# A change to a kernel

A Trainium2 kernel in raw Bass. Each change is traced through the code before it is run; then its result is given, and at the end why.

## The inputs

From the reference program:

~~~python
kernel_name = 'mk_adaln_attn_ffn_d1_seqx_r4_13d50c'
~~~

The reference program's inputs, by name, type and shape:

~~~text
x: float32 [2, 1024, 256]
cond_1024: float32 [2, 256]
mask_SxS_bk0: bool [1024, 1024]
L0_cond_score_w: float32 [256, 1]
L0_cond_score_b: float32 [1]
L0_attn_rms_w: float32 [256]
L0_attn_in_proj: float32 [256, 1024]
L0_attn_conv_w: float32 [512, 4]
L0_attn_conv_b: float32 [512]
L0_attn_x_proj: float32 [512, 48]
L0_attn_dt_w: float32 [16, 512]
L0_attn_dt_b: float32 [512]
L0_attn_A_log: float32 [512, 16]
L0_attn_D: float32 [512]
L0_attn_out_proj: float32 [512, 256]
L0_cond2_Wq: float32 [256, 256]
L0_cond2_Wk: float32 [256, 256]
L0_cond2_Wv: float32 [256, 256]
L0_cond2_Wt: float32 [256, 256]
L0_cond2_Wo: float32 [256, 256]
L0_ffn_w1_w: float32 [1024, 256]
L0_ffn_w1_s: float32 [1024]
L0_ffn_w2_w: float32 [1024, 256]
L0_ffn_w2_s: float32 [1024]
L0_ffn_h1_w: float32 [1024, 1024]
L0_ffn_h1_s: float32 [1024]
L0_ffn_h2_w: float32 [1024, 1024]
L0_ffn_h2_s: float32 [1024]
L0_ffn_w3_w: float32 [256, 1024]
L0_ffn_w3_s: float32 [256]
~~~

## The kernel

This version passes the check below. Parts that the changes do not touch are left out, as marked.

~~~python
import numpy as np
import concourse.bass as bass
from concourse import mybir
from concourse.alu_op_type import AluOpType as ALU
from contextlib import ExitStack
F32 = mybir.dt.float32
U8 = mybir.dt.uint8
I32 = mybir.dt.int32
ACT = mybir.ActivationFunctionType
AX = mybir.AxisListType
P = 128
B, S, DM = 2, 1024, 256
DI, NS, DR, KC = 512, 16, 16, 4
NH, HE = 16, 16
HID = 1024
KD = DM // P
CT = DI // P
T = 512
NT = T // P
HALVES = S // T
NCH = B * HALVES
NG = B * S // P
# ... lines 23 to 25 left out
NQ = P // QR
# ... lines 27 to 64 left out
def epilogue_slots(e):
    return slots(LAST_EPILOGUE if e == NCH - 2 else EPILOGUE, e)
def attention_jobs(b):
    return [("A", b, 0), ("G", b, 0), ("A", b, 1), ("G", b, 1)] + [(name, b, 0) for name in ("GT", "M", "RR", "S0", "S1", "PT", "YV", "YT", "VV", "WO")]
def all_slots():
    head = [("F", 0, 0)]
    head += [("T", 0, k) for k in range(KD)] + [("I", 0, m) for m in range(CT)] + [("V", 0, m) for m in range(HEAD_CONV, CT)]
    head += [("X", 0, 0), ("XT", 0, 0)] + [("D", 0, m) for m in range(CT)]
    beside = [[] for _ in range(2 * NCH * NS)]
    for c in range(NCH):
        at = 2 * c * NS
        if c == 0:
            for m in range(CT):
                beside[m // 2] += [("Z", 0, m)]
            beside[4] += [("TP", 0, 0)]
            beside[6] += [("U", 0, 0)]
# ... lines 81 to 83 left out
        if c + 1 < NCH:
            for h, jobs in prologue_slots(c + 1).items():
                beside[at + h] += jobs
    for i, job in enumerate(attention_jobs(0)):
        beside[2 * (NCH - 1) * NS + ATT[i]] += [job]
    for i, job in enumerate(attention_jobs(1)[:2]):
        beside[2 * (NCH - 1) * NS + ATT1[i]] += [job]
    tail = []
    for s, jobs in sorted(epilogue_slots(NCH - 1).items()):
        tail += jobs
    tail += attention_jobs(1)[2:]
    tail += [("W12", 0, 0), ("WT", 0, 0)]
    tail += [("H", 1, 0), ("FL", 0, 0), ("HT", 1, 0), ("H", 2, 0), ("HT", 2, 0)]
    tail += [("W3", 0, 0), ("FB", 0, 0), ("FB", 1, 0)]
    return head, beside, tail
BATCH_STEPS = [f"{x}{i}" for i in range(GB // 2) for x in ("turn_x", "turn_x_out")]
BATCH_STEPS += ["a", "a_out", "g", "g_out", "m", "m_out", "r", "r_out", "s0", "s0_out", "s1", "s1_out"]
BATCH_STEPS += [f"{x}{i}" for i in range(GB // 2) for x in ("v", "v_out")]
TILE_STEPS = ["mask"] + [f"{x}{h}" for h in range(NH) for x in ("row", "add", "max", "neg", "exp", "recip", "norm", "turn", "turn_out", "pv")]
TILE_STEPS += ["o_out", "turn_o", "turn_o_out", "wo", "wo_out", "w12", "w1_out", "w2_out", "silu", "gated", "h1", "h1_out", "gelu1",
               "h2", "h2_out", "gelu2", "w3", "w3_out", "turn_f", "sum"]
HEAD, BESIDE, TAIL = all_slots()
ORDER = HEAD + [job for jobs in BESIDE for job in jobs] + TAIL
# ... lines 107 to 114 stand in the diff
    with ctx:
        def sb(name, shape, dt=F32):
            return ctx.enter_context(nc.sbuf_tensor(name, shape, dt))
        def sem(name):
            return ctx.enter_context(nc.semaphore(name))
        xt = sb("xt", [P, NG, DM])
        x1T = sb("x1T", [P, KD, S])
        wi = sb("wi", [P, KD * 2 * DI])
        wo = sb("wo", [P, CT, DM])
        wx = sb("wx", [P, CT, XW])
        wdt = sb("wdt", [DR + 1, DI])
        aw = sb("aw", [P, 5, KD, DM])
# ... lines 127 to 130 left out
        xr = sb("xr", [P, CT * (T + KC - 1)])
        par = [sb(f"par{i}", [P, 4, CT * T]) for i in range(2)]
        scanmem = sb("scanmem", [P, BSLOTS * BROWS * T + RING * CT * T])
        hc = sb("hc", [P, 2, T])
        xnT = sb("xnT", [P, KD, T])
        yTd = sb("yTd", [P, 2, 2, DI])
        dbc = sb("dbc", [XW, T])
        CTs = sb("CTs", [P, 2, NT, NS])
# ... lines 139 to 146 left out
        fr = sb("fr", [P, 3, B])
# ... lines 148 to 151 left out
        tpD = sb("tpD", [P, KD, B, NH])
        u = sb("u", [P, KD, B * NH])
# ... lines 154 to 164 left out
        ff_silu = sb("ff_silu", [P, KH, B])
# ... lines 166 to 171 left out
        sel_head, sel_w12, sel_h = sel[:, 0:NH], sel[:, NH:NH + 2 * NQ], sel[:, NH + 2 * NQ:NH + 2 * NQ + 2 * B]
        sel_batch = sel[:, NH + 2 * NQ + 2 * B:]
# ... lines 174 to 185 left out
        def scaling(n):
            return par[n % 2][:, 1, 0:NT * P].rearrange("p (i t) -> p i t", i=NT)
        win = wi[:, :].rearrange("p (k o) -> p k o", k=KD)
        Bb = scanmem[:, 0:BSLOTS * BROWS * T].rearrange("p (r t) -> p r t", t=T)
        hb = scanmem[:, BSLOTS * BROWS * T:].rearrange("p (r m t) -> p r m t", r=RING, m=CT)
        xr3 = xr[:, :].rearrange("p (m t) -> p m t", m=CT)
        dg = diag[:, :].rearrange("p (m k q) -> p m k q", m=CT, k=KC)
        magrow = x1T[:, 0, :]
        junk = yTd[:, 1, :, :].rearrange("p a b -> p (a b)")
        mrow = x1T[:, 1, 0:S // 4].bitcast(U8)
        wt = par[1][:, 3, S:S + KD * DM].rearrange("p (k o) -> p k o", k=KD)
# ... lines 197 to 202 stand in the diff
        gmask = par[1][:, 2, S:S + S // 4].bitcast(U8)
        gout = par[1][:, 2, S + S // 2:S + S // 2 + DM]
        gf1 = par[1][:, 3, 0:HID].rearrange("p (m t) -> p m t", m=KH)
        gf2 = par[1][:, 3, HID:2 * HID].rearrange("p (m t) -> p m t", m=KH)
        small = yTd[:, 0, :, :]
        go = small[:, 0, 0:DM]
        goT = small[:, 0, DM:2 * DM].rearrange("p (k t) -> p k t", k=KD)
        gz = small[:, 1, 0:DM].rearrange("p (k t) -> p k t", k=KD)
        gf3 = small[:, 1, DM:2 * DM].rearrange("p (k t) -> p k t", k=KD)
        g_row, y_row = sm[:, 0:DM], sm[:, DM:2 * DM]
        row, row3, w3_row = yTd[:, 0, 0, :], yTd[:, 0, 1, 0:DM], yTd[:, 0, 1, DM:2 * DM]
        last_slot = scanmem[:, BSLOTS * BROWS * T + (RING - 1) * CT * T:]
# ... lines 215 to 221 left out
        dA = ctx.enter_context(nc.psum_tensor("dA", [P, 2, T], F32))
        hT = ctx.enter_context(nc.psum_tensor("hT", [P, 2, DI], F32))
        yacc = ctx.enter_context(nc.psum_tensor("yacc", [P, 2, DI], F32))
        pp = ctx.enter_context(nc.psum_tensor("pp", [P, 2, 512], F32))
        brow = nc.dram_tensor("brow", [NCH, NS, T], F32, kind="Internal").ap()
        s_vec, s_w, s_aw, s_mrow = sem("vec_in"), sem("w_in"), sem("aw_in"), sem("mrow_in")
        s_x = [sem(f"x_in{i}") for i in range(NCH)]
        s_ff1, s_ff2, s_ff3, s_ffh1, s_ffh2 = (sem(f"ff_in{i}") for i in range(5))
        s_scales, mask_in, gmask_in = sem("scales_in"), sem("mask_in"), sem("general_mask_in")
        bb_in = [sem(f"bb_in{i}") for i in range(BSLOTS)]
        brow_out, out_done, gout_done = sem("brow_out"), sem("out_done"), sem("general_out_done")
        job_full = sem("job_full")
        job_free = [sem("job_free0"), sem("job_free1")]
        da_ready, bx_ready, scan_done = sem("da_ready"), sem("bx_ready"), sem("scan_done")
        hT_ready, mul_done, red_done, mac_done = sem("hT_ready"), sem("mul_done"), sem("red_done"), sem("mac_done")
        carry_done, gated = sem("carry_done"), sem("gated")
        scl_ready, scaling_ready, halo_ready = sem("scl_ready"), sem("scaling_ready"), sem("halo_ready")
        xi_ready, pool_xi_ready, product_tanh_ready = sem("xi_ready"), sem("pool_xi_ready"), sem("product_tanh_ready")
        half_ready, diag_ready = sem("half_ready"), sem("diag_ready")
        conv_ready, conv_tanh_ready = sem("conv_ready"), sem("conv_tanh_ready")
        pool_conv_ready, pool_tanh_ready = sem("pool_conv_ready"), sem("pool_tanh_ready")
        tanh_ready, abs_ready, sp_ready = sem("tanh_ready"), sem("abs_ready"), sem("sp_ready")
        dx_ready = sem("dx_ready")
        ss_dve, ss_act, mag_pe, mag_act, ranked = sem("ss_dve"), sem("ss_act"), sem("mag_pe"), sem("mag_act"), sem("ranked")
        aexp_ready, A_ready, rstd_ready, fe_ready, init_done = (sem(x) for x in ("aexp_ready", "A_ready", "rstd_ready", "fe_ready", "init_done"))
# ... lines 247 to 252 stand in the diff
        def wait_full(eng, job):
            eng.wait_ge(job_full, INDEX[job] + 1)
        def wait_read(eng, job):
            q = INDEX[job]
            eng.wait_ge(job_free[q % 2], q // 2 + 1)
        def bank(job):
            return pp[:, INDEX[job] % 2, :]
        def freed(job):
            return job_free[INDEX[job] % 2]
# ... lines 262 to 280 left out
        def _(sp):
            def load_x(c):
                g = c * NT
                sp.dma_start(xt[:, g:g + NT, :], x[g * P:(g + NT) * P, :].rearrange("(g p) d -> p g d", p=P)).then_inc(s_x[c], 16)
# ... lines 285 to 297 left out
            sp.dma_start(mrow, mask[0:1, :].to_broadcast([P, S])).then_inc(s_mrow, 16)
            for n in range(NCH):
                wait_read(sp, ("X", n, 0))
                sp.dma_start(brow[n], dbc[DR + 1:DR + 1 + NS, :]).then_inc(brow_out, 16)
                sp.wait_ge(brow_out, 16 * (n + 1))
                for j in range(PIECES):
# ... lines 304 to 307 left out
                    src = brow[n:n + 1, j * BROWS:(j + 1) * BROWS, :].to_broadcast([P, BROWS, T])
                    sp.dma_start(Bb[:, slot * BROWS:(slot + 1) * BROWS, :], src).then_inc(bb_in[slot], 16)
            wait_full(sp, ("Z", NCH - 1, 3))
# ... lines 311 to 313 left out
            wait_full(sp, ("O", NCH - 2, 1))
            sp.dma_start(w3_row, w3_s.to_broadcast([P, DM])).then_inc(s_ff3, 16)
            sp.dma_start(H1, fh1.rearrange("(k p) o -> p k o", p=P)).then_inc(s_ffh1, 16)
            sp.wait_ge(hT_ready, NCH * NS * NT)
            for rows_, w in ((scale_w12[0:2 * QR, :], w1_s), (scale_w12[2 * QR:, :], w2_s)):
                for half in range(2):
                    sp.dma_start(rows_[half * QR:(half + 1) * QR, :], w[:, half * 512:(half + 1) * 512].to_broadcast([QR, 512])).then_inc(s_scales, 16)
            for rows_, w in ((scale_h1, h1_s), (scale_h2, h2_s)):
                for half in range(2):
                    sp.dma_start(rows_[half * 2 * QR:(half + 1) * 2 * QR, :], w[:, half * 512:(half + 1) * 512].to_broadcast([2 * QR, 512])).then_inc(s_scales, 16)
            wait_full(sp, ("Y", NCH - 1, 3))
            sp.dma_start(H2, fh2.rearrange("(k p) o -> p k o", p=P)).then_inc(s_ffh2, 16)
# ... lines 326 to 333 stand in the diff
            sp.wait_ge(flag_ready, 1)
            with sp.If(sp.value_load(flag_i[0:1, 0:1], min_val=0, max_val=1)):
                for b in range(B):
                    base = batch_base(b) + len(BATCH_STEPS)
                    for i in range(GB):
                        step(sp, b, "mask", i)
                        sp.dma_start(gmask, mask[i * P:(i + 1) * P, :]).then_inc(gmask_in, 16)
# ... lines 341 to 345 left out
        def _(pe):
            mm = nc.tensor.matmul
            def job_F(job, o):
                pe.wait_ge(s_vec, 32)
                for b in range(B):
                    for k in range(KD):
                        c0 = VEC["cond"][0] + k * B + b
                        last = mm(o[:, b:b + 1], vec[:, c0:c0 + 1].to_broadcast([P, P]), v("score_w")[:, k:k + 1], start=k == 0, stop=k == KD - 1)
                return last
            def job_TP(job, o):
                pe.wait_ge(s_aw, 16 * 7)
                cond = v("cond").rearrange("p (k b) -> p k b", k=KD)
                for m in range(KD):
                    for k in range(KD):
                        last = mm(o[:, m * B:(m + 1) * B], wt[:, k, m * P:(m + 1) * P], cond[:, k, :], start=k == 0, stop=k == KD - 1)
                return last
            def job_U(job, o):
                wait_read(pe, ("TP", 0, 0))
                for k in range(KD):
                    for m in range(KD):
                        last = mm(o[:, k * B * NH:(k + 1) * B * NH], aw[:, 0, m, k * P:(k + 1) * P], tpD[:, m, :, :], start=m == 0, stop=m == KD - 1)
                return last
            def job_T(job, o):
                _, n, k = job
                pe.wait_ge(scaling_ready, NT * (n + 1))
                for i in range(NT):
                    last = mm(o[:, i * P:(i + 1) * P], xt[:, n * NT + i, k * P:(k + 1) * P], scaling(n)[:, i, :], start=True, stop=True)
                return last
            def in_proj(n, o, col):
                wait_read(pe, ("T", n, 1))
                for k in range(KD):
                    last = mm(o, win[:, k, col:col + P], xnT[:, k, :], start=k == 0, stop=k == KD - 1)
                return last
            def job_I(job, o):
                _, n, m = job
                if n == 0 and m == 0:
                    wait_read(pe, ("T", n, 0))
# ... lines 383 to 387 left out
            def job_V(job, o):
                _, n, m = job
                wait_read(pe, ("I", n, m))
# ... lines 391 to 393 left out
                for k in range(KC):
                    last = mm(o, dg[:, m, k, :], xr3[:, m, k:k + T], start=k == 0, stop=k == KC - 1)
                return last
            def job_X(job, o):
                _, n, _ = job
                for m in range(CT):
# ... lines 400 to 405 left out
                    last = mm(o[0:XW, :], wx[:, m, :], xi(n)[:, m, :], start=m == 0, stop=m == CT - 1)
                return last
            def job_XT(job, o):
                _, n, _ = job
                wait_read(pe, ("X", n, 0))
                w = XW
                for i in range(NT):
                    last = nc.tensor.transpose(o[:, i * w:(i + 1) * w], dbc[:, i * P:(i + 1) * P], ident[0:w, 0:w])
                return last
            def job_D(job, o):
                _, n, m = job
                wait_read(pe, ("X", n, 0))
                return mm(o, wdt[:, m * P:(m + 1) * P], dbc[0:DR + 1, :], start=True, stop=True)
            def skip(o, e, i, m, first):
                mm(o[:, m * P:(m + 1) * P], diagD[:, m, :], xi(e)[:, m, i * P:(i + 1) * P], start=first, stop=False, skip_group_check=True)
            def add_turned(o, m, src, last):
                return mm(o[:, m * P:(m + 1) * P], src, ident, start=False, stop=last, is_transpose=True, skip_group_check=True)
# ... lines 423 to 430 stand in the diff
            def job_O(job, o):
                _, e, j = job
                if j:
                    for i in (1, 3):
                        wait_read(pe, ("Y", e, i))
                pe.wait_ge(gated, 2 * (e + 1))
                if e == 0 and j == 0:
                    pe.wait_ge(half_ready, 3)
                for i in range(2):
                    t0 = (j + 2 * i) * P
                    for m in range(CT):
                        last = mm(o[:, i * DM:(i + 1) * DM], dx(e)[:, m, t0:t0 + P], wo[:, m, :], start=m == 0, stop=m == CT - 1)
                return last
            def job_R(job, o):
                _, e, j = job
                wait_read(pe, ("O", e, j))
                for k in range(KD):
                    for i in range(2):
                        g = e * NT + j + 2 * i
                        last = nc.tensor.transpose(o[:, (2 * k + i) * P:(2 * k + i + 1) * P], xt[:, g, k * P:(k + 1) * P], ident)
                return last
            def job_A(job, o):
                _, b, h = job
                for j in range(2):
                    wait_read(pe, ("R", b * HALVES + h, j))
                if b == 0:
                    wait_read(pe, ("U", 0, 0))
                for i in range(NT):
                    for k in range(KD):
                        t0 = h * T + i * P
                        last = mm(o[:, i * NH:(i + 1) * NH], x1T[:, k, t0:t0 + P], u[:, k, b * NH:(b + 1) * NH], start=k == 0, stop=k == KD - 1)
                return last
            def heads_by_rows(o, w, first, tiles):
                for i in range(tiles):
                    q = i % NQ * QR
                    last = mm(o[q:q + QR, 0:DM], w[:, i, :], xt[:, first + i, :], start=i < NQ, stop=i + NQ >= tiles, tile_position=(0, q))
                return last
            def features_up(o, src):
                for k in range(KD):
                    last = mm(o[:, k * NH:(k + 1) * NH], src[:, k * P:(k + 1) * P], sel_head, start=True, stop=True)
                return last
            def rows_by_heads(b, o, w):
                for k in range(KD):
                    for i in range(GB):
                        last = mm(o[:, k * NH:(k + 1) * NH], xt[:, b * GB + i, k * P:(k + 1) * P], w[:, i, 0:NH], start=i == 0, stop=i == GB - 1)
                return last
            def weight_by_heads(o, w, src):
                for m in range(KD):
                    for k in range(KD):
                        last = mm(o[:, m * NH:(m + 1) * NH], aw[:, w, k, m * P:(m + 1) * P], src[:, k, :], start=k == 0, stop=k == KD - 1)
# ... lines 481 to 485 left out
            def job_GT(job, o):
                wait_read(pe, ("G", job[1], 1))
                return features_up(o, g_row)
            def job_M(job, o):
                wait_read(pe, ("GT", job[1], 0))
                return weight_by_heads(o, 1, g_sb)
            def job_RR(job, o):
                wait_read(pe, ("M", job[1], 0))
                return weight_by_heads(o, 2, qD)
            def scores(job, o, j):
                wait_read(pe, ("RR", job[1], 0))
# ... lines 497 to 508 left out
            def job_YV(job, o):
                wait_read(pe, ("PT", job[1], 0))
                return heads_by_rows(o, pT, job[1] * GB, GB)
            def job_YT(job, o):
                wait_read(pe, ("YV", job[1], 0))
                return features_up(o, y_row)
            def job_VV(job, o):
                wait_read(pe, ("YT", job[1], 0))
                return weight_by_heads(o, 3, yv)
            def job_WO(job, o):
                wait_read(pe, ("VV", job[1], 0))
                for m in range(KD):
                    for k in range(KD):
                        last = mm(o[:, m:m + 1], aw[:, 4, k, m * P:(m + 1) * P], ov[:, k:k + 1], start=k == 0, stop=k == KD - 1)
                return last
            def turned_back(o, chosen):
                n = chosen.shape[1]
                for c in range(NQ):
                    last = mm(o[:, c * n:(c + 1) * n], row[:, c * P:(c + 1) * P], chosen, start=True, stop=True)
                return last
            def job_W12(job, o):
                wait_read(pe, ("WO", 0, 0))
                wait_read(pe, ("WO", 1, 0))
                pe.wait_ge(s_ff1, 16)
                pe.wait_ge(s_ff2, 16)
                for k in range(KD):
                    for j in range(NQ):
                        w, half = (W1, W2)[j // 2], j % 2
                        last = mm(o[j * QR:(j + 1) * QR, :], z_sb[:, k, :], w[:, k, half * 512:(half + 1) * 512], start=k == 0, stop=k == KD - 1,
                                  tile_position=(0, j * QR))
                return last
            def job_WT(job, o):
                wait_read(pe, ("W12", 0, 0))
# ... lines 542 to 545 left out
            def job_H(job, o):
                layer = job[1]
                wait_read(pe, ("WT", 0, 0) if layer == 1 else ("HT", 1, 0))
                pe.wait_ge(s_ffh1 if layer == 1 else s_ffh2, 16)
                w = H1 if layer == 1 else H2
                for i in range(KH // 2):
                    for j in range(NQ):
                        half, k = j // 2, 2 * i + j % 2
                        last = mm(o[j * QR:(j + 1) * QR, :], ff[:, layer - 1, k, :], w[:, k, half * 512:(half + 1) * 512], start=i == 0, stop=i == KH // 2 - 1,
                                  tile_position=(0, j * QR))
                return last
            def job_HT(job, o):
                wait_read(pe, ("H", job[1], 0))
                return turned_back(o, sel_h)
            def job_W3(job, o):
                wait_read(pe, ("HT", 2, 0))
                pe.wait_ge(s_ff3, 32)
                for i in range(KH // NQ):
                    for j in range(NQ):
                        k = NQ * i + j
                        last = mm(o[j * QR:(j + 1) * QR, 0:DM], ff[:, 0, k, :], W3[:, k, :], start=i == 0, stop=i == KH // NQ - 1, tile_position=(0, j * QR))
                return last
            def job_FB(job, o):
                wait_read(pe, ("W3", 0, 0))
                return mm(o[:, 0:DM], sel_batch[:, job[1]:job[1] + 1].to_broadcast([P, P]), row3, start=True, stop=True)
            jobs = dict(F=job_F, TP=job_TP, U=job_U, T=job_T, I=job_I, Z=job_Z, V=job_V, X=job_X, XT=job_XT, D=job_D, Y=job_Y,
                        O=job_O, R=job_R, A=job_A, G=job_G, GT=job_GT, M=job_M, RR=job_RR, S0=job_S0, S1=job_S1, PT=job_PT, YV=job_YV, YT=job_YT,
                        VV=job_VV, WO=job_WO, W12=job_W12, WT=job_WT, FL=job_FL, H=job_H, HT=job_HT, W3=job_W3, FB=job_FB)
# ... lines 574 to 583 stand in the diff
                    pe.wait_ge(scan_done, CT * (n + 1))
                e = 2 * n + i // 2
                if e >= 1:
                    pe.wait_ge(mac_done if i % 2 else mul_done, e)
                for m in range(CT):
                    last = nc.tensor.transpose(hT[:, i % 2, m * P:(m + 1) * P], hb[:, n % RING, m, i * P:(i + 1) * P], ident)
                last.then_inc(hT_ready, 1)
            def reduce(n, i):
# ... lines 592 to 595 left out
                if s == 0:
# ... lines 597 to 599 left out
                    for m in range(CT):
                        skip(o, c, i, m, m == 0)
                for m in range(CT):
                    last = add_turned(o, m, hc[:, e % 2, m * P:(m + 1) * P], s == NS - 1)
                last.then_inc(red_done, 1)
            run(("F", 0, 0))
            for b in range(B):
# ... lines 607 to 609 left out
                dst = yacc if b == 0 else hT
                for i in range(GB):
                    last = nc.tensor.transpose(dst[:, i // 4, (i % 4) * P:(i % 4 + 1) * P], ss[:, b * GB + i:b * GB + i + 1].to_broadcast([P, P]), ident)
                last.then_inc(mag_pe, 1)
                keep_warm(WARM_HEAD[b])
            for job in HEAD[1:]:
                run(job)
            pe.wait_ge(mag_act, 2)
            for c in range(NCH):
                for s in range(NS):
# ... lines 620 to 622 left out
                        transposes(n - 1, 1)
                    for job in BESIDE[2 * n]:
                        run(job)
                    if n:
                        transposes(n - 1, 2)
                        transposes(n - 1, 3)
                        reduce(n - 1, 0)
# ... lines 630 to 635 stand in the diff
            reduce(n - 1, 0)
            reduce(n - 1, 2)
            for job in TAIL:
                run(job)
                keep_warm(WARM.get(job, 0))
            def general_batch(b):
                def did(ins):
                    ins.then_inc(chain, 1)
                for j in range(GB // 2):
                    step(pe, b, f"turn_x{j}")
                    for k in range(KD):
                        for i in range(2):
                            last = nc.tensor.transpose(pp[:, 0, (2 * k + i) * P:(2 * k + i + 1) * P], xt[:, b * GB + 2 * j + i, k * P:(k + 1) * P], ident)
                    did(last)
                step(pe, b, "a")
                for i in range(GB):
                    for k in range(KD):
                        last = mm(pp[:, 0, i * NH:(i + 1) * NH], x1T[:, k, i * P:(i + 1) * P], u[:, k, b * NH:(b + 1) * NH], start=k == 0, stop=k == KD - 1)
# ... lines 654 to 660 left out
                for j in range(2):
                    step(pe, b, f"s{j}")
                    for k in range(KD):
                        last = mm(pp[0:NH, 0, :], r_sb[:, k, 0, 0:NH], x1T[:, k, j * 512:(j + 1) * 512], start=k == 0, stop=k == KD - 1)
                    did(last)
                for j in range(GB // 2):
                    step(pe, b, f"v{j}")
                    for i in range(2):
                        for k in range(KD):
                            t0 = (2 * j + i) * P
                            last = mm(pp[:, 0, i * DM:(i + 1) * DM], x1T[:, k, t0:t0 + P], aw[:, 3, k, :], start=k == 0, stop=k == KD - 1)
                    did(last)
                with pe.Fori(0, GB) as t:
                    for h in range(NH):
                        step(pe, b, f"row{h}", t)
                        for j in range(2):
                            last = mm(hT[:, j, :], ident[0:NH, h:h + 1].to_broadcast([NH, P]), sm[0:NH, j * 512:(j + 1) * 512], start=True, stop=True)
# ... lines 678 to 683 left out
                        for i in range(GB):
                            last = mm(dA[:, 0, h * HE:(h + 1) * HE], gpT[:, i, :], gv[:, i, h * HE:(h + 1) * HE], start=i == 0, stop=i == GB - 1)
# ... lines 686 to 690 left out
                    def layer(dst, w, src, outs_, ins_):
                        for m in range(outs_):
                            for k in range(ins_):
                                last = mm(dst(m), w[:, k, m * P:(m + 1) * P], src[:, k, :], start=k == 0, stop=k == ins_ - 1)
# ... lines 695 to 717 left out
            with pe.If(pe.value_load(flag_i[0:1, 0:1], min_val=0, max_val=1)):
                pe.wait_ge(out_done, 16 * 2 * B)
# ... lines 720 to 722 left out
        def _(act):
# ... lines 724 to 727 left out
            def ev_U(job, o):
                return A(u[:, :, :], o[:, 0:KD * B * NH].rearrange("p (k j) -> p k j", k=KD), ACT.Copy)
            def ev_T(job, o):
                _, n, k = job
                if n:
                    wait_full(act, ("Z", n - 1, 3))
                return A(xnT[:, k, :], o, ACT.Copy, scale=v("rms_w")[:, k:k + 1])
            def ev_I(job, o):
                _, n, m = job
                if m == 0:
# ... lines 738 to 741 left out
                    if n % HALVES == 0:
# ... lines 743 to 746 left out
                        A(xr3[:, :, 0:KC - 1], zero[:, :, :], ACT.Copy).then_inc(halo_ready, 1)
                    else:
                        wait_full(act, ("V", n - 1, 3))
                        wait_read(act, ("I", n - 1, 3))
                        wait_read(act, ("I", n - 1, 2))
                        A(xr3[:, :, 0:KC - 1], xr3[:, :, T:T + KC - 1], ACT.Copy).then_inc(halo_ready, 1)
                    act.wait_ge(halo_ready, n + 1)
                return A(xr3[:, m, KC - 1:], o, ACT.Copy)
            def ev_V(job, o):
                _, n, m = job
                if n >= 2:
                    wait_full(act, ("Y", n - 2, 3))
# ... lines 759 to 764 left out
            def ev_X(job, o):
                _, n, _ = job
                if n:
                    wait_full(act, ("D", n - 1, 3))
                    act.wait_ge(brow_out, 16 * n)
                return A(dbc[:, :], o[0:XW, :], ACT.Identity, bias=v("dt_one")[0:XW, :])
            def ev_XT(job, o):
# ... lines 772 to 775 left out
                return A(CTs[:, n % 2, :, :], o[:, 0:NT * w].rearrange("p (i w) -> p i w", i=NT)[:, :, DR + 1 + NS:w], ACT.Copy)
# ... lines 777 to 782 left out
            def ev_Z(job, o):
                _, n, m = job
                if n >= 2:
                    wait_read(act, ("Y", n - 2, 3))
                    wait_read(act, ("Y", n - 2, 1))
# ... lines 788 to 790 left out
            def ev_D(job, o):
# ... lines 792 to 799 left out
            def ev_R(job, o):
                _, e, j = job
                if e == HALVES:
                    wait_full(act, ("S1", 0, 0))
# ... lines 804 to 806 left out
                return A(dst, o.rearrange("p (k i t) -> p k i t", k=KD, i=2), ACT.Copy)
            def ev_A(job, o):
# ... lines 809 to 811 left out
                return A(a_sb[:, h * NT:(h + 1) * NT, 0:NH], o[:, 0:NT * NH].rearrange("p (i h) -> p i h", i=NT), ACT.Copy)
            def ev_GT(job, o):
                return A(g_sb[:, :, :], o[:, 0:KD * NH].rearrange("p (k h) -> p k h", k=KD), ACT.Copy)
            def ev_RR(job, o):
                src = o[:, 0:KD * NH].rearrange("p (k h) -> p k h", k=KD)
                return A(r_sb[:, :, :, 0:NH], src[:, :, None, :].to_broadcast([P, KD, NQ, NH]), ACT.Copy, scale=HE ** -0.5)
            def softmax(b):
                act.wait_ge(mx_ready, b + 1)
                A(sm[:, :], sm[:, :], ACT.Exp, bias=st[:, 1:2], accum_out=st[:, 2:3]).then_inc(p_ready, 1)
            def ev_PT(job, o):
                return A(pT[:, :, 0:NH], o[:, 0:GB * NH].rearrange("p (i h) -> p i h", i=GB), ACT.Copy)
            def ev_YV(job, o):
                act.wait_ge(recip_ready, job[1] + 1)
                return A(y_row, o[:, 0:DM], ACT.Copy, scale=st[:, 3:4])
            def ev_YT(job, o):
# ... lines 827 to 836 stand in the diff
                if name == "D" and n and i == 0:
                    exp_ln_table()
                if name == "D":
                    softplus(n, i)
# ... lines 841 to 851 stand in the diff
                if g % NT == 0 or (g < GB and g % NT == 1):
                    act.wait_ge(s_x[g // NT], 16)
                A(hb[:, 0, g % CT, 0:DM], xt[:, g, :], ACT.Square, accum_out=ss[:, g:g + 1]).then_inc(ss_act, 1)
            for i, g in enumerate(range(1, GB, 2)):
                if i:
                    act.wait_ge(ss_act, i)
                square(g)
            wait_read(act, ("F", 0, 0))
            A(fr[:, 1, :], fr[:, 0, :], ACT.Exp, scale=-1.0).then_inc(fe_ready, 1)
            def rstd(b):
# ... lines 862 to 866 left out
                own.mark(A(lnv[:, gs], ss[:, gs], ACT.Ln, bias=eps[:, :], scale=1.0 / DM))
# ... lines 868 to 877 left out
            for i in range(2):
                A(magrow[:, i * 512:(i + 1) * 512], hT[:, i, :], ACT.Copy).then_inc(mag_act, 1)
            for job in HEAD:
                read(job)
                if job == ("I", 0, CT - 1):
# ... lines 883 to 886 left out
            def exp_step(n, m):
                c, s = n // NS, n % NS
                i = n * CT + m
                if s == 0:
                    wait_read(act, ("D", c, m))
# ... lines 892 to 896 left out
            def mul_step(n, i):
                c, s = n // NS, n % NS
                e = 2 * n + i // 2
                act.wait_ge(hT_ready, NT * n + i + 1)
                if e >= 2:
                    act.wait_ge(red_done, e - 1)
                A(hc[:, e % 2, :], hT[:, 0, :], ACT.Copy, scale=CTs[:, c % 2, i, s:s + 1]).then_inc(mul_done, 1)
            def carry_step(n):
                c, s = n // NS, n % NS
                if c % HALVES == 0:
                    act.wait_ge(scan_done, CT * (n + 1))
                    A(carry[:, s, :], hb[:, n % RING, :, T - 1], ACT.Copy).then_inc(carry_done, 1)
            for c in range(NCH):
                for s in range(NS):
# ... lines 911 to 917 left out
                    if c + 1 < NCH and 2 * s == POOL_TANH_AT:
# ... lines 919 to 926 left out
                    if c + 1 < NCH and 2 * s + 1 == POOL_TANH_AT:
                        pool_conv_tanh(c + 1)
            n = NCH * NS
            mul_step(n - 1, 0)
            mul_step(n - 1, 2)
            for job in BESIDE[-1] + TAIL:
                read(job)
                if job[0] == "WO":
                    act.preload_act_table(ACT.Silu)
                if job[0] == "WT":
                    wait_full(act, job)
                    src = bank(job)[:, 0:2 * KH * B].rearrange("p (c j b) -> p c j b", c=NQ, j=NQ)
                    A(ff_silu.rearrange("p (h c) b -> p c h b", h=2), src[:, :, 0:2, :], ACT.Silu).then_inc(silu_ready, 1)
                    act.preload_act_table(ACT.Gelu)
            def general_batch(b):
                def did(ins):
                    ins.then_inc(chain, 1)
                for j in range(GB // 2):
                    step(act, b, f"turn_x_out{j}")
                    did(A(x1T[:, :, 2 * j * P:2 * (j + 1) * P], pp[:, 0, :].rearrange("p (k t) -> p k t", k=KD), ACT.Copy))
                step(act, b, "a_out")
                did(A(a_sb[:, :, 0:NH], pp[:, 0, 0:GB * NH].rearrange("p (i h) -> p i h", i=GB), ACT.Copy))
                step(act, b, "g_out")
                did(ev_GT(None, pp[:, 0, :]))
                step(act, b, "r_out")
                did(ev_RR(None, pp[:, 0, :]))
                for j in range(2):
                    step(act, b, f"s{j}_out")
                    did(A(sm[0:NH, j * 512:(j + 1) * 512], pp[0:NH, 0, :], ACT.Copy))
                for j in range(GB // 2):
                    step(act, b, f"v_out{j}")
                    did(A(gv[:, 2 * j:2 * j + 2, :], pp[:, 0, :].rearrange("p (i o) -> p i o", i=2), ACT.Copy))
                with act.Fori(0, GB) as t:
                    for h in range(NH):
# ... lines 961 to 963 left out
                        did(A(gpT, yacc[:, :, :].rearrange("p a (i t) -> p (a i) t", i=4), ACT.Copy))
                    step(act, b, "turn_o_out", t)
                    did(A(goT, pp[:, 0, 0:DM].rearrange("p (k t) -> p k t", k=KD), ACT.Copy))
                    step(act, b, "wo_out", t)
                    did(A(gz, pp[:, 0, 0:DM].rearrange("p (k t) -> p k t", k=KD), ACT.Copy))
# ... lines 969 to 975 left out
            with act.If(act.value_load(flag_i[0:1, 0:1], min_val=0, max_val=1)):
                for b in range(B):
                    general_batch(b)
        @block.gpsimd
        def _(pool):
# ... lines 981 to 991 left out
            for m in range(CT):
                nc.gpsimd.tensor_scalar(diagD[:, m, :], ident, v("D")[:, m:m + 1], 1.0, ALU.mult, ALU.mult).then_inc(diag_ready, 1)
            pool.wait_ge(s_aw, 16 * 7)
            nc.gpsimd.tensor_scalar(wo[:, :, :], wo[:, :, :], 0.5, 1.0, ALU.mult, ALU.mult).then_inc(half_ready, 1)
            def input_step(n, pair):
# ... lines 997 to 1003 left out
                if n >= RING:
                    pool.wait_ge(hT_ready, NT * (n - RING + 1))
# ... lines 1006 to 1009 left out
                nc.gpsimd.tensor_tensor(hb[:, n % RING, ms, :], dx(c)[:, ms, :], Bb[:, row:row + 1, :].to_broadcast([P, 2, T]), ALU.mult).then_inc(bx_ready, 1)
            own = Own(pool, pool_own)
            def conv_finish(n):
                acc, t = xi(n)[:, POOL_TILE, :], delta(n)[:, POOL_TILE, :]
                pool.wait_ge(pool_tanh_ready, n)
                own.mark(nc.gpsimd.tensor_scalar(t, t, 1.0, 1.0, ALU.add, ALU.mult))
                own.after()
                nc.gpsimd.tensor_tensor(acc, acc, t, ALU.mult).then_inc(pool_xi_ready, 1)
            def row_scaling(n):
# ... lines 1019 to 1021 left out
                for i in range(NT):
                    g = n * NT + i
                    nc.gpsimd.tensor_scalar(scaling(n)[:, i, :], ident, scl[:, g:g + 1], 1.0, ALU.mult, ALU.mult).then_inc(scaling_ready, 1)
            def conv_taps(n, taps):
                m = POOL_TILE
                acc = xi(n)[:, m, :]
                for k in taps:
                    if k == 0:
                        wait_read(pool, ("I", n, m))
                        pool.wait_ge(halo_ready, n + 1)
                        if n >= 2:
                            wait_full(pool, ("Y", n - 2, 3))
                            pool.wait_ge(red_done, 2 * NS * (n - 1))
                        tap = nc.gpsimd.tensor_scalar(acc, xr3[:, m, 0:T], half_w[:, m * KC:m * KC + 1], half_b[:, m:m + 1], ALU.mult, ALU.add)
                    else:
                        own.after()
                        own.mark(nc.gpsimd.tensor_scalar(delta(n)[:, m, :], xr3[:, m, k:k + T], half_w[:, m * KC + k:m * KC + k + 1], 1.0, ALU.mult, ALU.mult))
                        own.after()
                        tap = nc.gpsimd.tensor_tensor(acc, acc, delta(n)[:, m, :], ALU.add)
# ... lines 1041 to 1044 left out
            def step_times_input(n, ms):
                for m in ms:
                    if n >= 2 and m == 0:
                        wait_full(pool, ("O", n - 2, 1))
                    wait_read(pool, ("D", n, m))
                    nc.gpsimd.tensor_tensor(dx(n)[:, m, :], delta(n)[:, m, :], xi(n)[:, m, :], ALU.mult).then_inc(dx_ready, 1)
            for c in range(NCH):
                for s in range(NS):
                    n = c * NS + s
                    if c + 1 < NCH and s == SCALING_AT:
                        row_scaling(c + 1)
                    input_step(n, 0)
                    input_step(n, 1)
                    if c + 1 < NCH and s == POOL_FINISH_AT:
                        conv_finish(c + 1)
                    if c + 1 < NCH and s in DX_AT:
                        step_times_input(c + 1, (0, 1) if s == DX_AT[0] else (2, 3))
                    if c + 1 < NCH and s in POOL_AT:
# ... lines 1063 to 1068 stand in the diff
            own = Own(dve, dve_own)
            def conv_taps(n, m, taps):
                acc = xi(n)[:, m, :]
                for k in taps:
                    if k == 0:
                        wait_read(dve, ("I", n, m))
                        dve.wait_ge(halo_ready, n + 1)
                        if n >= 2:
                            wait_full(dve, ("Y", n - 2, 3))
                            dve.wait_ge(red_done, 2 * NS * (n - 1))
                        tap = V.tensor_scalar(acc, xr3[:, m, 0:T], half_w[:, m * KC:m * KC + 1], half_b[:, m:m + 1], ALU.mult, ALU.add)
                    else:
                        own.after()
                        tap = V.scalar_tensor_tensor(acc, xr3[:, m, k:k + T], half_w[:, m * KC + k:m * KC + k + 1], acc, ALU.mult, ALU.add)
# ... lines 1083 to 1086 left out
            def conv_finish(n, m):
                dve.wait_ge(conv_tanh_ready, m + 1)
                V.scalar_tensor_tensor(xi(n)[:, m, :], delta(n)[:, m, :], 1.0, xi(n)[:, m, :], ALU.add, ALU.mult).then_inc(xi_ready, 1)
            def first_scaling():
                dve.wait_ge(scl_ready, 1)
                for i in range(NT):
                    V.tensor_scalar(scaling(0)[:, i, :], ident, scl[:, i:i + 1], None, ALU.mult).then_inc(scaling_ready, 1)
            def ev_F(job, o):
                return V.tensor_scalar(fr[:, 0, :], o[:, 0:B], v("score_b"), None, ALU.add)
            def ev_TP(job, o):
                tp = o[:, 0:KD * B].rearrange("p (m b) -> p m b", m=KD)
                return V.tensor_tensor(tpD[:, :, :, :], bm[:, :, None, :].to_broadcast([P, KD, B, NH]), tp[:, :, :, None].to_broadcast([P, KD, B, NH]), ALU.mult)
            def gate_tile(e, i, o):
                for m in (CT - 2, CT - 1):
                    wait_read(dve, ("Z", e, m))
# ... lines 1102 to 1107 left out
            def ev_V(job, o):
                _, n, m = job
                dve.wait_ge(product_tanh_ready, convs_turned(n, m))
                return V.scalar_tensor_tensor(xi(n)[:, m, :], o, 1.0, xi(n)[:, m, :], ALU.add, ALU.mult)
            def ev_Z(job, o):
                _, n, m = job
                dve.wait_ge(tanh_ready, CT * n + m + 1)
                return V.scalar_tensor_tensor(gate(n)[:, m, :], gate(n)[:, m, :], 1.0, o, ALU.add, ALU.mult)
            def ev_D(job, o):
                _, n, m = job
                dve.wait_ge(sp_ready, CT * n + m + 1)
                V.scalar_tensor_tensor(delta(n)[:, m, :], o, 0.0, delta(n)[:, m, :], ALU.max, ALU.add).then_inc(freed(job), 1)
# ... lines 1120 to 1125 left out
            def ev_O(job, o):
                _, e, j = job
                for i in range(2):
                    g = e * NT + j + 2 * i
                    last = V.scalar_tensor_tensor(xt[:, g, :], xt[:, g, :], keep1[:, g:g + 1], o[:, i * DM:(i + 1) * DM], ALU.mult, ALU.add)
                return last
            def ev_G(job, o):
                _, b, h = job
                if h == 0:
                    return V.tensor_copy(g_row, o[:, 0:DM])
                wait_read(dve, ("G", b, 0))
                return V.tensor_tensor(g_row, g_row, o[:, 0:DM], ALU.add)
            def ev_M(job, o):
                return V.tensor_tensor(qD[:, :, :], o[:, 0:KD * NH].rearrange("p (m h) -> p m h", m=KD), bm, ALU.mult)
            def ev_S0(job, o):
                if job[1]:
                    wait_full(dve, ("GT", 1, 0))
                return V.tensor_tensor(sm[:, 0:512], o, negm[:, 0:512], ALU.add)
            def ev_S1(job, o):
                return V.tensor_tensor(sm[:, 512:1024], o, negm[:, 512:1024], ALU.add)
            def softmax(b):
                wait_read(dve, ("S1", b, 0))
                own.mark(V.reduce_max(st[:, 0:1], sm[:, 512:1024], AX.X))
# ... lines 1149 to 1154 left out
            def ev_VV(job, o):
                own.mark(V.tensor_tensor(ovj[:, :, :], o[:, 0:KD * NH].rearrange("p (m h) -> p m h", m=KD), bm, ALU.mult))
                own.after()
                return V.reduce_sum(ov[:, :], ovj[:, :, :], AX.X)
# ... lines 1159 to 1163 left out
            def ev_WT(job, o):
                dve.wait_ge(silu_ready, 1)
                dve.wait_ge(ff_zero, 1)
                src = o[:, 0:2 * KH * B].rearrange("p (c j b) -> p c j b", c=NQ, j=NQ)
                gate_, dst = ff_silu.rearrange("p (h c) b -> p c h b", h=2), ff[:, 0, :, 0:B].rearrange("p (h c) b -> p c h b", h=2)
                return V.tensor_tensor(dst, gate_, src[:, :, 2:4, :], ALU.mult)
            def ev_W3(job, o):
# ... lines 1171 to 1177 stand in the diff
            def compare_rows():
                dve.wait_ge(mask_in, 32)
                m3 = mask_w.rearrange("p (g w) -> p g w", g=GB)
                own.mark(V.tensor_tensor(m3, m3, mask_0[:, None, :].to_broadcast([P, GB, S // 4]), ALU.bitwise_xor))
                own.after()
                V.reduce_max(flag[:, 0:1], mask_w, AX.X).then_inc(flag_row, 1)
            def ev_FL(job, o):
                own.mark(V.reduce_max(flag[0:1, 1:2], o[0:1, 0:P], AX.X))
# ... lines 1186 to 1189 left out
            evs = dict(F=ev_F, TP=ev_TP, V=ev_V, D=ev_D, G=ev_G, Z=ev_Z, Y=ev_Y, O=ev_O, M=ev_M, S0=ev_S0, S1=ev_S1, VV=ev_VV, W12=ev_W12, H=ev_H, WT=ev_WT, W3=ev_W3, FB=ev_FB, FL=ev_FL)
            def read(job):
                if job[0] in evs:
                    wait_full(dve, job)
                    last = evs[job[0]](job, bank(job))
                    if last is not None:
                        last.then_inc(freed(job), 1)
                if job[0] == "S0":
                    wait_read(dve, job)
                    own.mark(V.reduce_max(st[:, 4:5], sm[:, 0:512], AX.X))
                if job[0] == "S1":
                    softmax(job[1])
                if job == ("VV", 1, 0):
                    compare_rows()
            for i, g in enumerate(range(0, GB, 2)):
                if g % NT == 0:
                    dve.wait_ge(s_x[g // NT], 16)
                V.tensor_tensor_reduce(out=hb[:, 1, i, 0:DM], in0=xt[:, g, :], in1=xt[:, g, :], scale=1.0, scalar=0.0, op0=ALU.mult, op1=ALU.add,
# ... lines 1208 to 1210 left out
            own.mark(V.tensor_scalar(fr[:, 2, :], fr[:, 1, :], 1.0, None, ALU.add))
# ... lines 1212 to 1215 left out
            def count(g, rows_, scratch):
                return V.tensor_scalar(scratch, rows_, ss[:, g:g + 1], None, ALU.is_gt, ALU.add, accum_out=cnt[:, g:g + 1])
            def kept(gs, b):
                own.mark(V.tensor_scalar(keep[:, gs], cnt[:, gs], 1.0, fr[:, 2, b:b + 1], ALU.add, ALU.is_le))
                own.after()
                V.tensor_scalar(keep1[:, gs], keep[:, gs], 1.0, None, ALU.add).then_inc(ranked, 1)
# ... lines 1222 to 1225 left out
            for g in range(NT):
# ... lines 1227 to 1261 left out
            def scan_step(n, m):
# ... lines 1263 to 1273 left out
                V.tensor_tensor_scan(hb[:, n % RING, m, :], dA[:, m % 2, :], hb[:, n % RING, m, :], start, ALU.mult, ALU.add).then_inc(scan_done, 1)
            def mac_step(n, i):
                c, s = n // NS, n % NS
                e = 2 * n + i // 2
                dve.wait_ge(hT_ready, NT * n + i + 1)
                dst = yTd[:, c % 2, i // 2, :]
                src, cs = hT[:, 1, :], CTs[:, c % 2, i, s:s + 1]
                if s == 0:
                    if c >= 2 and i == 1:
                        wait_full(dve, ("Y", c - 2, 3))
                    V.tensor_scalar(dst, src, cs, None, ALU.mult).then_inc(mac_done, 1)
                else:
                    dve.wait_ge(mac_done, e - 1)
                    V.scalar_tensor_tensor(dst, src, cs, dst, ALU.mult, ALU.add).then_inc(mac_done, 1)
# ... lines 1288 to 1402 left out
~~~

## The check

Each version is built for the chip and then run in the instruction-level simulator with its race detector on. The run must end, and the outputs must be finite and agree with the reference within bounds. A version can fail by a data race, a semaphore race, a deadlock, NaN or inf, wrong values, a read of memory that it has not written, or a refusal by the build. The simulator fills memory that was never written with NaN and refuses most reads of bytes that still belong to an earlier tile. The race detector takes semaphore waits and drains, with what follows from them, as order. Queue order serves between TensorE's matmuls and transposes, except in the row-tile case below; on another engine it does not order a compute instruction's write after an earlier compute instruction's read, whatever the distance. It also counts as data races, when nothing orders them, two engines on one PSUM bank and 32-partition quadrant, reads included; two matmuls from different row tiles of one tiling mode into one bank and quadrant; and two Pool instructions in which different Q7 cores both read or both write the same 16 partitions, the cores being counted from each operand's start partition. A wait on an engine's compute instruction covers its earlier compute instructions. Most reads of SBUF or PSUM bytes last written under another tensor's name are refused, padding included.

## Change 1, to the kernel above

~~~diff
--- before.py
+++ after.py
@@ -107,8 +107,9 @@
 INDEX = {job: q for q, job in enumerate(ORDER)}
 def to_read(h):
     return BESIDE[h - 1] if h else []
-WARM = {**{(name, 1, 0): 2 for name in ("GT", "M", "RR", "PT", "YV", "YT", "VV", "WO")}, ("A", 1, 1): 2, ("G", 1, 1): 2,
-        ("S1", 1, 0): 12, ("WT", 0, 0): 4}
+WARM = {**{(name, 1, 0): 2 for name in ("GT", "M", "RR", "PT", "YV", "YT", "VV", "WO")}, ("G", 1, 1): 2,
+        ("S1", 1, 0): 12, ("R", 3, 0): 4, ("R", 3, 1): 4, ("A", 1, 1): 4, ("W12", 0, 0): 9, ("WT", 0, 0): 6, ("H", 1, 0): 4, ("HT", 1, 0): 2,
+        ("H", 2, 0): 4, ("HT", 2, 0): 2}
 WARM_HEAD = [18, 6]
 def build(nc, x, w_in, w_out, w_x, w_dt, wq, wqT, wk, wvT, wtT, woT, f1, f2, fh1, fh2, f3, mask, w1_s, w2_s, h1_s, h2_s, w3_s, vecs, consts, out):
     ctx = ExitStack()
@@ -197,6 +198,7 @@
         mask_w = par[1][:, 1, :].bitcast(I32)
         mask_0 = hc[:, 0, 0:S // 4].bitcast(I32)
         outs = par[1][:, 0:3:2, :].rearrange("p a (g d) -> p a g d", d=DM)
+        fb_row = hc[:, 1, 0:DM]
         gv = par[1][:, 0, :].rearrange("p (i o) -> p i o", i=GB)
         gadd, gsc = par[1][:, 1, 0:S], par[1][:, 1, S:2 * S]
         gpT = par[1][:, 2, 0:S].rearrange("p (i t) -> p i t", i=GB)
@@ -247,6 +249,7 @@
         dve_own, act_own, pool_own = sem("dve_own"), sem("act_own"), sem("pool_own")
         mx_ready, p_ready, recip_ready = sem("mx_ready"), sem("p_ready"), sem("recip_ready")
         silu_ready, out_ready, ff_zero, pads_zero = sem("silu_ready"), sem("out_ready"), sem("ff_zero"), sem("pads_zero")
+        row_copied, pool_out_ready = sem("row_copied"), sem("pool_out_ready")
         flag_row, flag_ready = sem("flag_row"), sem("flag_ready")
         chain = sem("general_chain")
         block = ctx.enter_context(nc.Block())
@@ -326,8 +329,11 @@
             sp.dma_start(mask_w, mask.bitcast(I32).rearrange("(g p) w -> p g w", p=P)).then_inc(mask_in, 16)
             sp.wait_ge(red_done, 2 * NCH * NS)
             sp.dma_start(mask_0, mask[0:1, :].bitcast(I32).to_broadcast([P, S // 4])).then_inc(mask_in, 16)
-            for i in range(2 * B):
-                sp.wait_ge(out_ready, i + 1)
+            for i in (0, 1, 3, 2):
+                if i == 3:
+                    sp.wait_ge(pool_out_ready, 1)
+                else:
+                    sp.wait_ge(out_ready, i + 1)
                 g = i * NT
                 sp.dma_start(out[g * P:(g + NT) * P, :].rearrange("(g p) d -> p g d", p=P), outs[:, i // 2, i % 2 * NT:i % 2 * NT + NT, :]).then_inc(out_done, 16)
             sp.wait_ge(out_done, 16 * 2 * B)
@@ -423,8 +429,9 @@
             def job_Y(job, o):
                 _, e, i = job
                 pe.wait_ge(mac_done, 2 * (NS * (e + 1) - 1) + i // 2 + 1)
-                for m in range(CT):
-                    skip(o, e, i, m, m == 0)
+                if e < NCH - 1:
+                    for m in range(CT):
+                        skip(o, e, i, m, m == 0)
                 for m in range(CT):
                     last = add_turned(o, m, yTd[:, e % 2, i // 2, m * P:(m + 1) * P], True)
                 return last
@@ -574,10 +581,12 @@
             def keep_warm(products):
                 for _ in range(products):
                     mm(dA[:, 0, 0:P], ident, ident, start=True, stop=True)
-            def run(job):
+            def wait_free(job):
                 q = INDEX[job]
                 if q >= 2:
                     pe.wait_ge(job_free[q % 2], q // 2)
+            def run(job):
+                wait_free(job)
                 jobs[job[0]](job, bank(job)).then_inc(job_full, 1)
             def transposes(n, i):
                 if i == 0:
@@ -630,6 +639,11 @@
                         reduce(n - 1, 2)
                     for job in BESIDE[2 * n + 1]:
                         run(job)
+            for i in (1, 3):
+                job = ("Y", NCH - 1, i)
+                wait_free(job)
+                for m in range(CT):
+                    skip(bank(job), NCH - 1, i, m, m == 0)
             n = NCH * NS
             for i in range(NT):
                 transposes(n - 1, i)
@@ -827,10 +841,12 @@
                 return A(yv[:, :, :], o[:, 0:KD * NH].rearrange("p (k h) -> p k h", k=KD), ACT.Copy)
             def ev_WO(job, o):
                 return A(z_sb[:, :, job[1]], o[:, 0:KD], ACT.Copy)
+            def ev_FB(job, o):
+                return A(fb_row, o[:, 0:DM], ACT.Copy)
             def ev_HT(job, o):
                 dst = ff[:, job[1] % 2, :, 0:B].rearrange("p (h c) b -> p c h b", h=2)
                 return A(dst, o[:, 0:KH * B].rearrange("p (c h b) -> p c h b", c=NQ, h=2), ACT.Gelu)
-            evs = dict(HT=ev_HT, U=ev_U, T=ev_T, I=ev_I, V=ev_V, X=ev_X, XT=ev_XT, Z=ev_Z, D=ev_D, R=ev_R, A=ev_A, GT=ev_GT, RR=ev_RR,
+            evs = dict(FB=ev_FB, HT=ev_HT, U=ev_U, T=ev_T, I=ev_I, V=ev_V, X=ev_X, XT=ev_XT, Z=ev_Z, D=ev_D, R=ev_R, A=ev_A, GT=ev_GT, RR=ev_RR,
                        PT=ev_PT, YV=ev_YV, YT=ev_YT, WO=ev_WO)
             def after_job(job):
                 name, n, i = job
@@ -841,11 +857,13 @@
                 if name == "S1":
                     softmax(n)
             def read(job):
+                if job[0] == "FB" and job[1] == 0:
+                    return
                 if job[0] in evs:
                     wait_full(act, job)
                     last = evs[job[0]](job, bank(job))
                     if last is not None:
-                        last.then_inc(freed(job), 1)
+                        last.then_inc(row_copied if job[0] == "FB" else freed(job), 1)
                 after_job(job)
             exp_ln_table()
             def square(g):
@@ -1063,6 +1081,9 @@
                         conv_taps(c + 1, range(0, 2) if s == POOL_AT[0] else range(2, KC))
             pool.wait_ge(hT_ready, NCH * NS * NT)
             nc.gpsimd.memset(ff, 0.0).then_inc(ff_zero, 1)
+            pool.wait_ge(row_copied, 1)
+            g = 3 * NT
+            nc.gpsimd.tensor_tensor(outs[:, 1, NT:2 * NT, :], xt[:, g:g + NT, :], fb_row[:, None, :].to_broadcast([P, NT, DM]), ALU.add).then_inc(pool_out_ready, 1)
         @block.vector
         def _(dve):
             V = nc.vector
@@ -1171,7 +1192,7 @@
                 return V.tensor_tensor(row3, o[:, 0:DM], w3_row, ALU.mult)
             def ev_FB(job, o):
                 b = job[1]
-                for j in range(2):
+                for j in range(2 - b):
                     g = b * GB + j * NT
                     V.tensor_tensor(outs[:, b, j * NT:(j + 1) * NT, :], xt[:, g:g + NT, :], o[:, None, 0:DM].to_broadcast([P, NT, DM]), ALU.add).then_inc(out_ready, 1)
                 return None
~~~

### Trace

1. The hunks, in order.
- `WARM`: counts of idle matmuls after tail jobs R(3,j), A(1,1), W12, WT, H and HT. They write `dA[:, 0, 0:P]`.
- `fb_row = hc[:, 1, 0:DM]`: a new view of `hc`.
- Semaphores `row_copied` and `pool_out_ready`.
- SP output loop: order (0, 1, 3, 2), with i=3 on `pool_out_ready`.
- `job_Y`: no `skip` matmuls for e = NCH-1 = 3.
- `wait_free` is split out of `run`.
- After the main PE loop, `skip` for Y(3,1) and Y(3,3) goes into `bank(job)` of `pp`.
- ACT `ev_FB`: copies `o[:, 0:DM]` to `fb_row`. `read` returns early for FB 0 and increments `row_copied` for FB 1.
- Pool: waits `row_copied`, then adds `xt` groups 12..15 and `fb_row` into `outs[:, 1, NT:2*NT, :]`.
- DVE `ev_FB`: `range(2 - b)`, so two adds for b=0 and one for b=1.

2. Warm matmuls. Could `dA` bank 0 still have a reader in the tail? The PE executes `transposes(n - 1, 0)` first, whose `pe.wait_ge(scan_done, CT * (n + 1))` covers the last scans, the last readers of `dA`. A scan follows the ACT exponent that wrote its `dA`, so that writer is finished too. The W12 and H matmuls use `tile_position=(0, j * QR)` into `pp`, not `dA`, so the two sets share no bank. The value left in `dA` has no reader before the general path rewrites it. Closed.

3. The moved `skip`. For i=1 and i=3, the first matmul has `start=True` at m=0, clearing the bank's bits; m=1..3 overwrite their own columns. Later `add_turned` has `start=False` and adds. Between the two come `transposes` (bank group `hT`) and `reduce` (into `yacc`), and no job in `pp` if the Y jobs head the tail. The arithmetic is that of the old order. `xi(3)` and `diagD` were complete before: job X(3) already read `xi(3)` on the PE. Readers waiting on Y full still cover the earlier matmuls, as a wait on an engine's compute instruction covers its earlier compute instructions.

4. Can `wait_free` for these two jobs hang? It needs `job_free[q % 2] >= q // 2`, so every earlier job of that bank must have been read. If Y(3,1) and Y(3,3) are adjacent at the head of TAIL, they take both banks and the two waits concern the last two jobs before TAIL. ACT reads `BESIDE[-1]` only after `mul_step(n - 1, 0)`, which waits `hT_ready` from transposes that the PE issues after these waits. A job in `BESIDE[-1]` read by ACT would therefore close a cycle; an empty last slot would not. `ATT`, `ATT1`, `EPILOGUE` and `LAST_EPILOGUE` lie in left-out lines, so this stays undecided and is not counted as a finding.

5. SP loop. `out_ready` reaches 1 and 2 from FB 0 (j=0, 1) and 3 from FB 1 (j=0). The trips are: i=0 waits 1, i=1 waits 2, i=3 waits `pool_out_ready` 1, i=2 waits `out_ready` 3. Each matches one increment of one engine. Rows: i=3 gives g=12 and `outs[:, 1, NT:2*NT]`, which is what the Pool writes with `g = 3 * NT`. `out_done` still totals 64. The values agree.

6. Pool operands. All are SBUF: `xt`, `fb_row` with a broadcast middle dimension, and `outs` in `par[1]`. The Pool has no PSUM access, and this is why the row is copied first. Are the `xt` writes of `ev_O` ordered before it? `row_copied` comes from ACT after `wait_full(act, ("FB", 1, 0))`. PE jobs before FB chain through `wait_read(pe, ("W3", 0, 0))` and so on back to the WO and G jobs, which rest on the R jobs, each of which waits O's read. The `outs` bytes had their last users in the same chain. Ordered.

7. `fb_row`. The bytes `hc[:, 1, :]` were written by ACT `mul_step` and last read by the PE in `reduce`. ACT's wait on FB 1 full covers the PE's earlier reads. ACT's own earlier write came before the PE read that follows it, so write after write is ordered too. `mask_0` is `hc[:, 0, ...]`, other bytes. The read by the Pool follows `row_copied`. The name under which these bytes are written stays `hc`.

8. The PSUM operand of FB 1. Who touches `bank(("FB", 1, 0))`? The PE writes it, then `job_full` reaches INDEX + 1. ACT's `read` runs `wait_full(act, job)` and then `A(fb_row, o[:, 0:DM], ACT.Copy)`, reading 128 partitions of that bank. DVE's `read` runs `wait_full(dve, job)` and then `V.tensor_tensor(outs[:, b, ...], xt[:, g:g + NT, :], o[:, None, 0:DM]...)` for j=0, reading the same 128 partitions, the same bank and the same columns. Does anything order the two reads?

9. Candidates for an order in step 8. `row_copied` is waited on only by `pool.wait_ge(row_copied, 1)`. `out_ready` is waited on only by SP in the printed lines. `ev_FB` on DVE is printed whole: `b = job[1]`, the loop, `g`, the add, `return None`; it has no wait. ACT's `ev_FB` is one line with no wait, and `read` adds only `wait_full`. DVE's FB 0 adds precede its FB 1 add on the same queue, but ACT skips FB 0 and does not wait for DVE. So after `job_full`, both engines are free to read one bank and all four quadrants at once.

10. Does a read against a read count? The Trainium skill's PSUM page states that ScalarE and VectorE accessing one bank × quadrant at once raise a collision, reads against reads included, with colliding reads returning wrong data. The check also names it a data race. The passing code shows the care that is missing here: in `ev_WT`, `dve.wait_ge(silu_ready, 1)` holds DVE until ACT has read the same bank. FB 1 has no such line.

11. FB 0 for comparison: ACT returns before touching the bank, so DVE reads it alone. FB 0 and FB 1 are consecutive in TAIL, hence in different `pp` banks, so DVE's FB 0 reads do not meet ACT's FB 1 read. Only the FB 1 bank conflicts.

12. Weighing. The unordered ACT and DVE reads of the FB 1 bank stand on printed lines on every schedule, since no semaphore links them. The possible hang of step 4 depends on unseen slot tables and would be met earlier if it existed, but no printed line shows a job there. Semaphores, values and the other aliases closed. The forecast is a data race: a PSUM bank conflict between ScalarE and VectorE.

Verdict before the run: it fails with a data race (chance of passing: 6 in 100).

### Result

The version failed with a data race.

~~~text
PsumBankConflict: PSUM bank conflict (core 0): Activation READ(pp) and the earlier DVE READ(pp) both use PSUM bank 6, partitions 0-31, and nothing orders them: the earlier instruction is DVE instruction #558 and engine Activation is only synchronized with DVE instructions through #555.
Prior Instruction I-8490 : DVE TensorTensor wait:S[job_full]>=139 out=[dt.float32@par1_set+4096:[[8192, 128], [1, 1024]]] in=[dt.float32@xt_set+2048:[[4096, 128], [1, 1024]], dt.float32@pp_set:[[1024, 128], [0, 4], [1, 256]]] op=AluOpType.add  update:S[out_ready]++1
Current Instruction I-6155 : ACT Activation wait:S[job_full]>=139 out=[dt.float32@hc_set+512:[[1024, 128], [1, 256]]] in=[dt.float32@pp_set:[[1024, 128], [1, 256]], 0, 1, 0] func=ActivationFunctionType.Copy  update:S[row_copied]++1
~~~

## Trying a fix

Step 8 found it. I-8490 is DVE's `ev_FB` add and I-6155 is ACT's `fb_row` copy. Both wait only for `job_full` 139 and read `pp` bank 6. DVE must wait for `row_copied`. That keeps the short copy first and Pool's add beside DVE's.

~~~diff
--- before.py
+++ after.py
@@ -1193,4 +1193,6 @@
             def ev_FB(job, o):
                 b = job[1]
+                if b:
+                    dve.wait_ge(row_copied, 1)
                 for j in range(2 - b):
                     g = b * GB + j * NT
~~~

The only ACT read of the FB 1 bank now completes before DVE reads it. ACT's copy waits for nothing that DVE does after this wait, so no cycle forms. `row_copied` is incremented once and both waits ask for 1. FB 0 uses the other bank. The run reached FB 1, so the feared hang of step 4 did not occur. A fault in left-out users of `hc` or in the Pool's output remains a modest risk. Chance of passing: 91 in 100.

The patched version passed the check.

The run confirms that with `dve.wait_ge(row_copied, 1)` for b=1 the check passes; the patched version was not run on a chip. The patch cures the fault, since one of the two orders is needed while both engines read the FB 1 bank. It gives up only the overlap of DVE's FB 1 add with ACT's copy. ACT could instead wait for `out_ready` 3 before copying, but then Pool's add could not start until DVE's had finished.

## Why change 1 failed

The deciding rule is in the check and on the PSUM page of the Trainium skill: two engines on one bank and quadrant need an order between them, reads included. In the kernel before the change DVE alone read FB. A chip would be harmed too when the reads overlap: the PSUM page measures ScalarE-read with VectorE-read as raising the error, with wrong data.

The trace in hindsight. Steps 8 to 10 decided it and hold. Step 4 left a possible hang open because the slot tables are left out; the failing run reached FB 1 and the patched version passed, so that doubt is settled for the simulator. Step 3's statement that `reduce` writes `yacc` also rested on left-out lines. The changed SP output order, the Pool add and ACT's copy from the FB 1 bank all stay in the patched version, so its pass agrees with steps 5 to 7, though no run tested them alone.

To carry over. When a change gives a PSUM result a second reader on another engine, look for a semaphore that orders the two readers. A shared wait on the matmul does not order the readers against each other, and two unordered reads of one bank and quadrant can collide when they overlap in time, whether or not they touch the same bytes.
